# A change to a kernel

A Trainium2 kernel in raw Bass. Each change is traced through the code before it is run; then its result is given, and at the end why.

## The inputs

The reference program's inputs, by name, type and shape:

~~~text
x: float32 [32, 64, 512]
ctx_4096: float32 [32, 64, 512]
pos_BxS2: int32 [32, 64]
mask_BxSxS2_ik0: int32 [32, 64, 64]
L0_xattn_Wq: float32 [512, 4096]
L0_xattn_Wk: float32 [512, 1024]
L0_xattn_Wv: float32 [512, 1024]
L0_xattn_Wo: float32 [4096, 512]
L0_ffn_kernel: float32 [512, 512]
L0_ffn_bias: float32 [512]
~~~

## The kernel

This version passes the check below. Parts that the changes do not touch are left out, as marked.

~~~python
from contextlib import ExitStack
import numpy as np
import concourse.bass as bass
from concourse import mybir
F32 = mybir.dt.float32
F32R = mybir.dt.float32r
BF16 = mybir.dt.bfloat16
FP16 = mybir.dt.float16
I32 = mybir.dt.int32
U32 = mybir.dt.uint32
U8 = mybir.dt.uint8
ALU = mybir.AluOpType
ACT = mybir.ActivationFunctionType
AX = mybir.AxisListType
HALVES = 2
GROUPS = 8
CHUNKS = 2
STEPS = HALVES * GROUPS * CHUNKS
PAIRS = 4 * STEPS
HALF = 8 * GROUPS
WO_RING = 6
LAST = HALVES * GROUPS - 1
QUANT = 20
# ... lines 24 to 29 stand in the diff
ASIDE = (PAIRS - 6, PAIRS - 4)
END = PAIRS + 11
ROWS = slice(0, 64), slice(64, 128)
X_AT = {HALF - 5 + t: 8 + t for t in range(8)}
ROPE_AT = {OPENED: 7} | {HALF - 4 + t: 8 + t for t in range(8)}
FFN_AT = {HALF + 4 + t: t for t in range(8)} | {PAIRS + 1 + t: 8 + t for t in range(8)}
def is_last(n):
    return n > PAIRS and n in FFN_AT
def f_place(f):
    return f % 2 if f >= 8 else 0
# ... lines 40 to 44 left out
def k_step(n):
    if n in (4, 6):
        return (n - 4) // 2
    return n // 4 if 8 <= n < PAIRS and n % 4 == 1 else None
# ... lines 49 to 55 left out
def quant_steps(n):
    parts = quant_parts(n)
    return sum(QUANT * i + PART[c].stop for i, c in parts[-1:]) if parts and parts[-1][1] < len(PART) else (
        QUANT * parts[-1][0] + QUANT if parts else 0)
# ... lines 60 to 76 left out
STREAM = weight_stream()
PLACE = {w[1:]: i for i, w in enumerate(STREAM)}
def streamed(n):
    return [i for i, w in enumerate(STREAM) if w[0] == n]
def lo_on_dve(i):
    _, kind, a, _ = STREAM[i]
# ... lines 83 to 85 left out
def bank_uses():
    out = [("x", T) for T in range(4)] + [("q", 0), ("x", 4), ("q", 1), ("q", 2), ("x", 5), ("q", 3), ("x", 6)]
    out += [("q", 4), ("k", 0)]
    for n in range(OPENED, END):
# ... lines 90 to 99 left out
        if k_step(n):
            out.append(("k", k_step(n)))
# ... lines 102 to 110 left out
BANK = {use: i % PROJ for i, use in enumerate(BANKS)}
# ... lines 112 to 114 left out
def build(nc, x, ctxT, pos, mask, wq, wk, wv, wo, fkT, fbias, table, eye, out):
    ctx = ExitStack()
    with ctx:
        def sb(name, shape, dt):
            return ctx.enter_context(nc.sbuf_tensor(name, shape, dt))
        def pb(name, shape):
            return ctx.enter_context(nc.psum_tensor(name, shape, F32))
        def sem(name):
            return ctx.enter_context(nc.semaphore(name))
# ... lines 124 to 127 left out
        CL, QL = sb("CL", [128, 4, 1024], F32R), sb("QL", [128, 4, 4, 128], F32R)
        KL, UL = sb("KL", [128, 4, 128], F32R), sb("UL", [128, 4, 256], F32R)
        OL = sb("OL", [128, WO_RING, 512], F32R)
        XH, XL = sb("XH", [128, 4, 1024], F32R), sb("XL", [128, 4, 1024], F32R)
        CH = sb("CH", [128, 4, 1024], F32R)
        acc = sb("acc", [128, 8, 512], F32)
        COS, SIN = sb("COS", [128, 1024], F32), sb("SIN", [128, 1024], F32)
        qT = sb("qT", [128, 2, 8, 4, 64], F32)
        kT = sb("kT", [128, 2, 512], F32)
        VS, PS = sb("VS", [128, 2, 8, 256], F32R), sb("PS", [128, 2, 256], F32R)
        QH, KH = sb("QH", [128, 4, 4, 128], F32R), sb("KH", [128, 4, 128], F32R)
        UH, OH = sb("UH", [128, 4, 256], F32R), sb("OH", [128, WO_RING, 512], F32R)
        rawx, rawm = sb("rawx", [128, 2, 512], F32), sb("rawm", [128, 256], F32)
# ... lines 141 to 148 stand in the diff
        F = sb("F", [128, 1024], FP16)
        FS = F, QR[:, 0].rearrange("p k t -> p (k t)").bitcast(FP16)
        FH, FL = ([a[:, 512 * i:512 * i + 512].rearrange("p (k t) -> p k t", k=4) for a in FS] for i in range(2))
        tiny = sb("tiny", [128, 76], F32)
        st6, mv0, ve0, rs0 = tiny[:, 0:6], tiny[:, 6:8], tiny[:, 8:9], tiny[:, 9:10]
        mhalf = tiny[:, 24:26]
        shift_last = tiny[:, 10:11]
        shift = tiny[:, 12:20]
        nmx, rsum, rinv = tiny[:, 12:16], tiny[:, 16:20], tiny[:, 20:24]
        idx = tiny[:, 28:44]
        amax, pw = tiny[:, 44:60], tiny[:, 60:76]
# ... lines 160 to 165 stand in the diff
        d_x = [sem(f"d_x{j}") for j in range(8)]
        d_out = [sem(f"d_out{j}") for j in range(8)]
        d_q, d_u = [sem(f"d_q{h}") for h in range(4)], [sem(f"d_u{g}") for g in range(2)]
        d_o, d_c = [sem(f"d_o{r}") for r in range(WO_RING)], [sem(f"d_c{t}") for t in range(8)]
# ... lines 170 to 178 stand in the diff
        a_ph, a_px, a_ah, a_vh, a_fh, a_w4 = (sem("a_ph"), sem("a_px"), sem("a_ah"), sem("a_vh"), sem("a_fh"),
# ... lines 180 to 190 stand in the diff
                                              sem("g_fb"))
        def freed(use):
            kind, i = use
            if kind == "q" and i in ALONE:
                return v_qs, ALONE.index(i) + 1
            return {"s": (v_pn, i + 1), "x": (v_xl, i + 1), "q": (a_qx, exchanged(i)), "k": (v_ks, i + 1), "v": (v_vl, i + 1),
                    "f": (v_fl, i + 1), "r": (a_cs, 2 * i + 2), "m": (v_fa, i + 1), "w": (a_w4, i + 1)}[kind]
        def lo_made(i):
            return (v_lo if lo_on_dve(i) else g_lo), lo_count(i)
# ... lines 200 to 226 left out
        def psum_high(s, t):
            place = {(0, 0): 3, (0, 1): 0, (0, 2): 1, (0, 3): 2, (1, 0): 0, (1, 1): 1, (1, 2): 2, (1, 3): 3}[s, t]
            a = (pS, pT, pO, pV.rearrange("p b t -> p (b t)"))[place]
            return a.rearrange("p (k t) -> p k t", k=4)
        def scores_place(m):
            return proj[:, BANK["s", m], 0:256] if m in ASIDE else pS[:, 0:256]
        def x_norm(T):
            if T < 4:
                return qT[:, 0].rearrange("p a h t -> p (a h t)")[:, 512 * T:512 * T + 512]
            if T < 6:
                return qT[:, 1].rearrange("p a h t -> p (a h t)")[:, 512 * T - 1024:512 * T - 512]
            return rawx[:, T % 2, :]
        def qx_place(i):
            return t3 if i in (1, 3, PAIRS - 1) else t2
        def kx_place(s):
            return t3 if s else bias
        def xt_place(T):
            return pT[:, :] if T == 7 else proj[:, BANK["x", T], :]
        def x_shift(T):
            return shift_last if T == 15 else shift[:, T:T + 1]
        def on_act(T):
            return T + 1 if T < 8 else 9 if T == 15 else None
        def x_source(T):
            return acc[:, T, :] if T < 8 else rawx[:, T % 2, :]
        def cs_rows(T):
            if T < 2:
                return t3[:, 256 * T:256 * T + 256]
            if T < 4:
                return t2[:, 256 * T - 512:256 * T - 256]
# ... lines 256 to 258 left out
        def cs_turned(T):
            if T >= 8:
                return proj[:, BANK["r", T], 0:256].rearrange("p (k t) -> p k t", k=2)
            where = (pS, pT, pO, pV.rearrange("p b t -> p (b t)"))[min(T, 3)]
# ... lines 263 to 269 left out
        for n in range(FIRST, END):
# ... lines 271 to 282 left out
        for use in rawm_order:
            filled += 32 if use[0] == "mask" else 16
            RAWM_LOADED[use] = filled
        def rawm_freed(use):
# ... lines 287 to 290 left out
            return {"mask": (v_mk, j + 1), "fk": (v_q, QUANT * j + QUANT)}[kind]
# ... lines 292 to 296 left out
        def f_split(f):
            return rawx[:, (f + 1) % 2, :].bitcast(FP16)
        def ffn_halves(f):
            p = proj[:, BANK["m", f], :]
            return [last_half(p, pT, i) for i in range(2)] if f == 15 else [(slice(0, 512), p)]
        block = ctx.enter_context(nc.Block())
        @block.sync
        def _(sp):
            def load_stream(some):
                for i in some:
                    _, kind, a, b = STREAM[i]
                    _, _, raw, src, loaded, _ = weight(kind, a, b)
                    if kind == "q" and a:
                        sp.wait_ge(e_qp, 4 * (2 * a - 1) + b + 1)
                    if kind == "k" and a:
                        sp.wait_ge(e_kp, 2 * a)
                    if kind == "v" and a - a % 2:
                        sp.wait_ge(e_vp, v_count(2 * (a - a % 2) - 3, 3))
                    if kind == "o" and o_late(a, b):
                        sp.wait_ge(e_vp, v_count(STEPS - 3, 3))
                    elif kind == "o" and 4 * a + b >= WO_RING:
                        before = 4 * a + b - WO_RING
                        if before % 4 < 2:
                            sp.wait_ge(e_of, before // 4 + 1)
                        else:
                            sp.wait_ge(e_op, 8 * (before // 4) + 8)
                    if kind == "c" and a >= 16:
                        sp.wait_ge(e_kp, a - 1)
                        sp.wait_ge(e_vp, v_count(a - 4, 3))
                    sp.dma_start(raw, src).then_inc(loaded, 16)
            def load_x(T):
                sp.dma_start(acc[:, T, :], x[T]).then_inc(d_x[T], 16)
            def fk_rows(i):
                return fkT[i // 2][:, 256 * (i % 2):256 * (i % 2) + 256]
            def store(f):
                sp.wait_ge(v_fa, f + 1)
                if f == 15:
                    sp.dma_start(out[f][:, 0:256], acc[:, 7, 0:256]).then_inc(d_out[7], 16)
                    sp.wait_ge(v_fa, f + 2)
                    sp.dma_start(out[f][:, 256:512], acc[:, 7, 256:512]).then_inc(d_out[7], 16)
                    return
                sp.dma_start(out[f], acc[:, f % 8, :]).then_inc(d_out[f % 8], 16)
            def turn_split(f):
                if f:
                    sp.wait_ge(e_fm, f)
                else:
                    sp.wait_ge(e_ct, 16)
# ... lines 344 to 349 stand in the diff
            load_x(2)
            load_x(3)
            load_stream(streamed(-1))
            load_x(4)
            load_x(5)
            load_stream(streamed(0)[:3])
            load_x(6)
            load_x(7)
# ... lines 358 to 369 stand in the diff
                    before = rawm_freed(("mask", m))
                    if before:
                        sp.wait_ge(*before)
                    for i in range(2):
                        sp.dma_start(rawm[64 * i:64 * i + 64, 0:128].rearrange("q (b k) -> q b k", b=2).bitcast(I32),
                                     mask[2 * m:2 * m + 2].rearrange("b q k -> q b k")).then_inc(d_rawm, 16)
                for i, c in quant_parts(n):
                    if c == 6:
                        s, v = rawm_freed(("fk", i))
                        sp.wait_ge(s, v)
                        sp.dma_start(rawm[:, 0:256], fk_rows(i)).then_inc(d_rawm, 16)
                    if c == 14 and i < 7:
                        sp.wait_ge(v_q, QUANT * i + 18)
                        sp.dma_start(F[:, 0:512].bitcast(F32), fk_rows(i + 1)).then_inc(d_fk, 16)
                if n == 8:
                    sp.dma_start(F[:, 0:512].bitcast(F32), fk_rows(0)).then_inc(d_fk, 16)
                if n - 1 in FFN_AT and n - 1 < PAIRS:
                    turn_split(FFN_AT[n - 1])
                if n - 2 in FFN_AT and n - 2 < PAIRS:
                    store(FFN_AT[n - 2])
                if n == 20:
                    sp.wait_ge(g_kr, 1)
                    sp.dma_start(bias[:, :], fbias).then_inc(d_bias, 16)
                j = n - HALF - 7
                if 0 <= j < 8:
                    sp.wait_ge(d_out[j], 16)
                    sp.dma_start(acc[:, j, :], x[8 + j]).then_inc(d_x[j], 16)
            for j in range(8):
                sp.wait_ge(d_out[j], 32 if j < 7 else 48)
        @block.tensor
        def _(pe):
            def three(dst, left, right):
                last = len(left) - 1
                for k, ((lh, ll), (rh, rl)) in enumerate(zip(left, right)):
                    pe.matmul(dst, lh, rh, start=k == 0, stop=False)
                    pe.matmul(dst, lh, rl, start=False, stop=False)
                    made = pe.matmul(dst, ll, rh, start=False, stop=k == last)
                return made
# ... lines 408 to 413 left out
            def turn(dst, src, n):
                for k in range(n):
                    made = pe.transpose(dst[:, 128 * k:128 * k + 128], src[:, 128 * k:128 * k + 128], ident[:, :])
                return made
            def turn_x(T):
                if T == 7:
                    pe.wait_ge(*lo_made(PLACE["c", 0, 2]))
# ... lines 421 to 427 left out
            def turn_f(f):
                b = bank(("f", f))
                pe.wait_ge(v_fn, f + 1)
                turn(proj[:, b], rawx[:, f % 2], 4).then_inc(e_ft, 1)
            def turn_rope(T):
                if T >= 8:
                    bank(("r", T))
                elif T >= 4:
                    pe.wait_ge(a_cs, 2 * T)
                elif T == 3:
                    pe.wait_ge(*lo_made(PLACE["c", 0, 0]))
                v = cs_turned(T)
                pe.wait_ge(d_cs[T % 8], 16 * (T // 8) + 16)
                for k in range(2):
                    made = pe.transpose(v[:, k], cs_rows(T)[:, 128 * k:128 * k + 128], ident[:, :])
                made.then_inc(e_ct, 1)
            def ffn_high(f):
                b = bank(("m", f))
                if f < 8:
                    pe.wait_ge(d_ft, 16 * f + 16)
# ... lines 448 to 454 stand in the diff
            def ffn_low(f):
                if f >= 8:
                    pe.wait_ge(v_fl, f + 1)
                for c, dst in ffn_halves(f):
                    for k in range(4):
                        made = pe.matmul(dst, FL[f_place(f)][:, k], W4[:, k, c], start=False, stop=k == 3)
                    made.then_inc(e_fm, 1)
            def ffn(f):
                if f == 0:
# ... lines 464 to 466 left out
            def project_q(n):
# ... lines 468 to 472 left out
                pe.wait_ge(*lo_made(PLACE["q", s // 2, h]))
# ... lines 474 to 481 left out
            def by_w_low(n):
                pe.wait_ge(*lo_made(PLACE["q", 0, n]))
                for k in range(4):
                    made = pe.matmul(proj[:, BANK["q", n], :], QL[:, n, k], XH[:, k, 0:512], start=False, stop=k == 3)
                made.then_inc(e_qp, 1)
            def project_k(s):
                b = bank(("k", s))
                c = slice(512 * (s % 2), 512 * (s % 2) + 512)
                pe.wait_ge(*lo_made(PLACE["k", s // 2, 0]))
                if s % 16 < 2:
                    for t in range(4):
                        pe.wait_ge(*lo_made(PLACE["c", s, t]))
                three(proj[:, b, :], [(KH[:, k], KL[:, k]) for k in range(4)],
                      [(CH[:, k, c], CL[:, k, c]) for k in range(4)]).then_inc(e_kp, 1)
            def project_v(s, t):
# ... lines 497 to 499 left out
                for G in (s // 2, s // 2 + 1):
                    pe.wait_ge(*lo_made(PLACE["v", G, 0]))
                pe.wait_ge(*lo_made(PLACE["c", s - s % 16 + s % 2, t]))
                three(proj[:, b, 0:256], [(CH[:, k, c], CL[:, k, c]) for k in range(4)],
                      [(UH[:, k, :], UL[:, k, :]) for k in range(4)]).then_inc(e_vp, 1)
            def scores(m):
                s, p = m // 4, m % 4
                pe.wait_ge(g_qr, 4 * s + 4)
                pe.wait_ge(g_kr, s + 1)
                if m in ASIDE:
                    bank(("s", m))
                elif m:
                    pe.wait_ge(v_pn, m - 1 if m - 1 in ASIDE else m)
                else:
                    pe.wait_ge(*lo_made(PLACE["c", 1, 0]))
                v = scores_place(m)
                for hp in range(2):
                    for b in range(2):
                        made = pe.matmul(v[:, 128 * hp + 64 * b:128 * hp + 64 * b + 64],
# ... lines 519 to 552 stand in the diff
                O = [o_place(G, h) for h in range(4)]
                pe.wait_ge(v_al, m + 1)
                if m:
                    pe.wait_ge(v_ac, m)
                if m == PAIRS - 1:
                    pe.wait_ge(v_pn, PAIRS)
                    for i in range(2):
                        c, dst = last_half(pO, pS, i)
                        for h, (oh, ol) in enumerate(O):
                            pe.matmul(dst, AH[:, m % 2, h], oh[:, c], start=h == 0, stop=False)
                            pe.matmul(dst, AH[:, m % 2, h], ol[:, c], start=False, stop=False)
                            made = pe.matmul(dst, AL[:, m % 2, h], oh[:, c], start=False, stop=h == 3)
                        made.then_inc(e_op, 1)
                    return
                if m % 8:
                    for h, (oh, ol) in enumerate(O):
                        pe.matmul(pO[:, :], AH[:, m % 2, h], oh, start=h == 0, stop=False)
                        pe.matmul(pO[:, :], AH[:, m % 2, h], ol, start=False, stop=False)
                        made = pe.matmul(pO[:, :], AL[:, m % 2, h], oh, start=False, stop=h == 3)
                        if m % 8 == 7 and h == 1:
                            made.then_inc(e_of, 1)
                    made.then_inc(e_op, 1)
                    return
                for h, (oh, _) in enumerate(O):
                    pe.wait_ge(a_hi, PLACE["o", G, h] + 1)
                    for a in (AH, AL):
                        pe.matmul(pO[:, :], a[:, m % 2, h], oh, start=h == 0 and a is AH, stop=False)
                for h, (_, ol) in enumerate(O):
                    pe.wait_ge(*lo_made(PLACE["o", G, h]))
                    made = pe.matmul(pO[:, :], AH[:, m % 2, h], ol, start=False, stop=h == 3)
                made.then_inc(e_op, 1)
            def keep_warm(count):
                for _ in range(count):
                    pe.transpose(pT[:, 0:128], ident[:, :], ident[:, :])
# ... lines 587 to 611 left out
            pe.wait_ge(a_hi, PLACE["q", 0, 2] + 1)
# ... lines 613 to 616 left out
            turn_x(5)
            project_q(3)
            turn_rope(5)
            turn_x(6)
            turn_x(7)
            project_k(0)
            turn_rope(6)
            for n in range(OPENED, END):
                m = n - 5
                if 0 <= n < PAIRS:
# ... lines 627 to 634 stand in the diff
                    turn_f(8)
                if n in ROPE_AT:
                    turn_rope(ROPE_AT[n])
                if k_step(n):
                    project_k(k_step(n))
                if v_tile(n):
                    project_v(*v_tile(n))
                for i, c in quant_parts(n - 1):
                    if c == 16:
                        b = bank(("w", i))
                        pe.wait_ge(v_q, QUANT * i + QUANT)
# ... lines 646 to 663 left out
        def _(act):
            def high(some):
                for i in some:
                    hi, _, raw, _, loaded, k = weight(*STREAM[i][1:])
                    act.wait_ge(loaded, 16 * k)
                    act.copy(hi, raw).then_inc(a_hi, 1)
            def to_psum(s, t):
                i = PLACE["c", s, t]
                if (s, t) == (0, 0):
                    act.wait_ge(e_xt, 4)
                elif s and t < 3:
                    act.wait_ge(*lo_made(PLACE["c", 0, t + 1]))
# ... lines 676 to 680 left out
                act.copy(psum_high(s, t), weight("c", s, t)[0].bitcast(F32)).then_inc(a_cp, 1)
            def x_high(T):
# ... lines 683 to 687 left out
                act.copy(XH[:, :, c], xt_place(T).rearrange("p (k t) -> p k t", k=4)).then_inc(a_xh, 1)
            def x_normalise(T):
                _, _, rs = ln_place(T)
                act.wait_ge(v_sh, on_act(T))
                act.activation(x_norm(T), x_source(T), ACT.Identity, bias=x_shift(T), scale=rs).then_inc(a_xn, 1)
            def f_split_high(f):
# ... lines 694 to 698 left out
                act.copy(f_split(f)[:, 0:512], rawx[:, f % 2, :]).then_inc(a_fh, 1)
            def f_high(f):
# ... lines 701 to 705 left out
                act.copy(FH[f_place(f)][:, :, :], proj[:, BANK["f", f], :].rearrange("p (k t) -> p k t", k=4)).then_inc(a_fh, 1)
            def rope(T):
# ... lines 708 to 713 left out
                act.copy(COS[:, c], cs_turned(T)[:, 0, :]).then_inc(a_cs, 1)
                act.copy(SIN[:, c], cs_turned(T)[:, 1, :]).then_inc(a_cs, 1)
            def first_ropes(pair):
                for table, k in ((COS, 0), (SIN, 1)):
                    for T in pair:
                        act.wait_ge(e_ct, T + 1)
                        act.copy(table[:, 128 * T:128 * T + 128], cs_turned(T)[:, k, :]).then_inc(a_cs, 1)
            def v_high(n):
# ... lines 722 to 724 left out
                act.wait_ge(e_vp, v)
                if s >= 2:
                    act.wait_ge(e_pv, 4 * (s - 2) + t + 1)
                for i in range(2):
                    act.copy(VS[ROWS[i], i, 4 * (s % 2) + t, :], proj[ROWS[i], b, 0:256]).then_inc(a_vh, 1)
            def out_high(m):
                act.wait_ge(e_pv, m + 1)
                if m >= 2:
                    act.wait_ge(e_op, m - 1)
# ... lines 734 to 744 stand in the diff
                act.wait_ge(g_qr, {2: 1, 4: 3}.get(i, i))
                t = qx_place(i)
                act.copy(t[0:64, :], proj[64:128, b, :])
                act.copy(t[64:128, :], proj[0:64, b, :]).then_inc(a_qx, 1)
            act.dma_start(acc[:, 0, :], x[0]).then_inc(d_x[0], 16)
            x_normalise(0)
            x_normalise(1)
            x_high(0)
            x_normalise(2)
# ... lines 754 to 759 left out
            high(streamed(0)[:1])
            to_psum(0, 0)
            high(streamed(0)[1:3])
# ... lines 763 to 767 left out
            high(streamed(0)[3:5])
            to_psum(0, 1)
            high(streamed(0)[5:])
# ... lines 771 to 780 left out
            high(streamed(3))
            rope(6)
            for n in range(OPENED, END):
# ... lines 784 to 792 left out
                for i, c in quant_parts(n - 2):
                    if c == 16:
                        d = slice(128 * (i // 2), 128 * (i // 2) + 128)
                        act.wait_ge(e_wt, i + 1)
                        act.copy(W4[:, 2 * (i % 2):2 * (i % 2) + 2, d],
# ... lines 798 to 802 left out
                high(streamed(n))
# ... lines 804 to 814 left out
                if 0 <= m < PAIRS:
                    v4 = scores_place(m).rearrange("p (a k) -> p a k", a=4)
# ... lines 817 to 819 left out
                    for a in range(4):
                        made = act.activation(v4[:, a], v4[:, a], ACT.Exp, bias=nmx[:, a:a + 1],
                                              accum_out=rsum[:, a:a + 1])
                    made.then_inc(a_ex, 1)
                if PAIRS - 1 <= n <= PAIRS + 1:
                    out_high(m - 2)
                if 0 <= m - 1 < PAIRS:
                    for i in range(2):
                        act.wait_ge(a_ph, 2 * (m - 1) + i + 1)
                        act.copy(PS[ROWS[1 - i], i, :], PS[ROWS[i], i, :].bitcast(F32)).then_inc(a_px, 1)
                if 0 <= m - 2 < PAIRS and n < PAIRS - 1:
# ... lines 831 to 836 stand in the diff
                    to_psum(1, 2)
        @block.vector
        def _(dve):
            def statistics(kind, i):
                at = LN[kind, i]
                mv, ve, _ = ln_place(i if kind == "x" else None)
                src, factor = (x_source(i), 1.0) if kind == "x" else (acc[:, i % 8, :], 1024.0)
                if kind == "x":
                    if i < 8:
# ... lines 846 to 854 left out
                dve.tensor_scalar(ve, mv[:, 1:2], 1e-5, 1.0 / factor ** 2, ALU.add, ALU.mult).then_inc(v_stat, 1)
            def last_sums():
                at = LN["f", 15]
                for i in range(2):
                    c, src = last_half(pO, pS, i)
                    dve.wait_ge(e_op, PAIRS + i)
                    dve.tensor_tensor(acc[:, 7, c], src, acc[:, 7, c], ALU.add).then_inc(v_ac, 1)
                    dve.wait_ge(v_ac, PAIRS + i)
                    made = dve.bn_stats(amax[:, 6 * i:6 * i + 6], acc[:, 7, c])
                made.then_inc(v_stat, 1)
                dve.wait_ge(v_stat, 3 * at + 1)
                dve.bn_aggr(mv0, amax[:, 0:12]).then_inc(v_stat, 1)
                dve.wait_ge(v_stat, 3 * at + 2)
                dve.tensor_scalar(ve0, mv0[:, 1:2], 1e-5, 1.0 / 1024.0 ** 2, ALU.add, ALU.mult).then_inc(v_stat, 1)
            def normalise(kind, i):
                mv, _, rs = ln_place(i if kind == "x" else None)
                dve.wait_ge(g_rs, rs_count(kind, i))
                if kind == "x":
                    dve.tensor_scalar(x_norm(i), x_source(i), mv[:, 0:1], rs, ALU.subtract, ALU.mult).then_inc(v_xn, 1)
                    return
                if i == 0:
                    dve.wait_ge(e_xt, 16)
                elif i <= 8:
                    dve.wait_ge(d_ft, 16 * i)
                elif i > 9:
                    dve.wait_ge(e_ft, i - 9)
                dve.tensor_scalar(rawx[:, i % 2, :], acc[:, i % 8, :], mv[:, 0:1], rs, ALU.subtract, ALU.mult).then_inc(v_fn, 1)
            def shift_mean(T):
                mv, _, rs = ln_place(T)
                dve.wait_ge(g_rs, rs_count("x", T))
                dve.tensor_scalar(x_shift(T), mv[:, 0:1], rs, -1.0, ALU.mult, ALU.mult).then_inc(v_sh, 1)
            def x_low(T):
                c = slice(128 * (T % 8), 128 * (T % 8) + 128)
                dve.wait_ge(a_xh, T + 1)
                dve.tensor_tensor(XL[:, :, c], xt_place(T).rearrange("p (k t) -> p k t", k=4),
                                  XH[:, :, c].bitcast(F32), ALU.subtract).then_inc(v_xl, 1)
            def low(i):
                hi, lo, raw, _, _, _ = weight(*STREAM[i][1:])
                if STREAM[i][2:] in IN_PSUM:
                    dve.wait_ge(a_cp, IN_PSUM.index(STREAM[i][2:]) + 1)
                    dve.tensor_tensor(lo, raw, psum_high(*STREAM[i][2:]), ALU.subtract).then_inc(v_lo, 1)
                    return
                dve.wait_ge(a_hi, i + 1)
                dve.tensor_tensor(lo, raw, hi.bitcast(F32), ALU.subtract).then_inc(v_lo, 1)
# ... lines 899 to 902 left out
            def f_split_low(f):
                dve.wait_ge(a_fh, f + 1)
                dve.tensor_tensor(f_split(f)[:, 512:1024], rawx[:, f % 2, :], f_split(f)[:, 0:512],
                                  ALU.subtract).then_inc(v_fl, 1)
            def f_low(f):
                dve.wait_ge(a_fh, f + 1)
                a = f_place(f)
                dve.tensor_tensor(FL[a][:, :, :], proj[:, BANK["f", f], :].rearrange("p (k t) -> p k t", k=4),
                                  FH[a][:, :, :], ALU.subtract).then_inc(v_fl, 1)
# ... lines 912 to 918 left out
                dve.wait_ge(e_fm, f + 1)
                dve.tensor_tensor(acc[:, f % 8, :], proj[:, BANK["m", f], :], acc[:, f % 8, :],
                                  ALU.add).then_inc(v_fa, 1)
            def rotate_k(s):
                dve.wait_ge(e_kp, s + 1)
                if s >= 2:
                    dve.wait_ge(e_qk, 4 * (s - 2) + 4)
                b = BANK["k", s]
                times_cos(b, kT[:, s % 2, :].rearrange("p (a t) -> p a t", t=64), s % 2).then_inc(v_kc, 1)
                if s:
                    dve.wait_ge(g_kr, s)
                    dve.wait_ge(g_qr, 4)
                times_sin(b, kx_place(s), s % 2).then_inc(v_ks, 1)
            def half_sin(b, t, j0, i):
                c = slice(512 * j0, 512 * j0 + 512)
                return dve.tensor_tensor(t[ROWS[i], :], proj[ROWS[1 - i], b, :], SIN[ROWS[1 - i], c], ALU.mult)
            def times_sin(b, t, j0):
                half_sin(b, t, j0, 0)
                return half_sin(b, t, j0, 1)
            def p_scaled(m):
                v4 = scores_place(m).rearrange("p (a k) -> p a k", a=4)
                dve.wait_ge(a_ex, m + 1)
# ... lines 941 to 949 stand in the diff
                                  pV[:, :, :].rearrange("p b (h t) -> p b h t", h=4),
                                  AH[:, m % 2].rearrange("p h (b t) -> p b h t", b=2).bitcast(F32),
                                  ALU.subtract).then_inc(v_al, 1)
            def times_cos(b, dst, j0):
                c = slice(512 * j0, 512 * j0 + 512)
                return dve.tensor_tensor(dst, proj[:, b, :].rearrange("p (a t) -> p a t", t=64),
                                         COS[:, c].rearrange("p (a t) -> p a t", t=64), ALU.mult)
            def query_cos(n):
                dve.wait_ge(e_qp, n + 1)
# ... lines 959 to 962 left out
            def query_sin(n):
                if n > 1:
                    dve.wait_ge(g_qr, n - 1)
# ... lines 966 to 970 left out
            B, g, r, p, w = pT[:, 256:512], pT[:, 256:264], pT[:, 264:272], pw[:, 0:8], amax[:, 0:8]
            A3, B3 = (a.rearrange("p (b k) -> p b k", k=32) for a in (A, B))
            gi, pi = g.bitcast(I32), p.bitcast(I32)
            def each(a):
                return a.unsqueeze(2).broadcast_to([128, 8, 32])
            def quantise(i, step):
                if step:
                    dve.wait_ge(v_q, QUANT * i + step)
# ... lines 979 to 985 left out
                if step == 3:
                    return dve.scalar_tensor_tensor(g, p, 1.5, g, ALU.mult, ALU.is_lt)
                if step == 4:
                    return dve.tensor_scalar(g, g, 2.0 ** -13, 2.0 ** -13, ALU.mult, ALU.add)
                if step == 5:
                    return dve.tensor_tensor(r, p, g, ALU.mult)
                if step == 6:
                    return dve.tensor_scalar(w.bitcast(I32), r.bitcast(I32), -1.0, float(0x79800000), ALU.mult, ALU.add)
# ... lines 994 to 997 left out
                if step == 9:
                    return dve.tensor_tensor(A3, B3, each(w), ALU.mult)
                if step == 10:
                    return dve.tensor_scalar(B, A, 5.0, 2.0, ALU.is_gt, ALU.mult)
                if step in (11, 12):
                    return dve.scalar_tensor_tensor(B, A, (3.5, 2.5)[step - 11], B, ALU.is_gt, ALU.add)
                if step == 13:
                    return dve.tensor_scalar(B, B, 2.0, None, ALU.mult)
                if step in (14, 15, 16, 17):
                    return dve.scalar_tensor_tensor(B, A, (1.75, 1.25, 0.75, 0.25)[step - 14], B, ALU.is_gt, ALU.add)
                if step == 18:
                    return dve.tensor_tensor(B3, B3, each(p), ALU.mult)
                if i:
                    dve.wait_ge(e_wt, i)
                dve.wait_ge(d_rawm, RAWM_LOADED["fk", i])
# ... lines 1013 to 1020 stand in the diff
            dve.wait_ge(v_idx, 1)
            dve.tensor_tensor(pw, idx.bitcast(I32), pw, ALU.add).then_inc(v_idx, 1)
            dve.wait_ge(v_idx, 2)
            dve.tensor_scalar(idx.bitcast(U32), pw, 0.0, 511.0, ALU.max, ALU.min).then_inc(v_idx, 1)
            statistics("x", 1)
            shift_mean(0)
            statistics("x", 2)
            shift_mean(1)
            statistics("x", 3)
# ... lines 1030 to 1037 left out
            low(PLACE["c", 0, 0])
# ... lines 1039 to 1049 left out
            low(PLACE["c", 0, 1])
            query_cos(2)
            x_low(5)
            low(PLACE["c", 0, 2])
            low(PLACE["c", 0, 3])
# ... lines 1055 to 1058 left out
            for n in range(OPENED, END):
                m = n - 5
                if 0 <= n - 9 < PAIRS:
                    o = n - 9
                    j = o % 8
                    dve.wait_ge(e_op, o + 1)
# ... lines 1065 to 1074 left out
                if v_tile(n - 1):
# ... lines 1076 to 1079 left out
                    for i in range(2):
                        made = dve.tensor_tensor(VS[ROWS[1 - i], i, 4 * (s % 2) + t, :], proj[ROWS[i], b, 0:256],
                                                 VS[ROWS[i], i, 4 * (s % 2) + t, :].bitcast(F32), ALU.subtract)
                    made.then_inc(v_vl, 1)
# ... lines 1084 to 1093 left out
                if n == 4:
                    rotate_k(0)
                    low(PLACE["c", 1, 0])
                    turn_mask(0)
                if n == 5:
                    low(PLACE["c", 1, 2])
                if 0 <= n < PAIRS:
                    s, h = n // 4, n % 4
                    dve.wait_ge(e_qp, n + 1)
                    if s >= 2:
                        dve.wait_ge(e_qk, 4 * (s - 2) + 4)
# ... lines 1105 to 1110 left out
                if n == 4:
                    low(PLACE["c", 1, 1])
                if 0 <= m < PAIRS:
                    v = scores_place(m)
                    j = m % 8
                    dve.wait_ge(e_qk, m + 1)
# ... lines 1117 to 1119 left out
                    dve.scalar_tensor_tensor(v3, mk[:, j:j + 1, :].broadcast_to([128, 2, 128]), MASKED, v3,
                                             ALU.mult, ALU.add).then_inc(v_sm, 1)
# ... lines 1122 to 1127 left out
                if n == 5:
                    low(PLACE["c", 1, 3])
                if n == PAIRS - 1:
                    dve.wait_ge(g_kr, STEPS)
                    half_sin(BANK["q", n], qx_place(n), 1, 0)
                if n == PAIRS:
                    half_sin(BANK["q", n - 1], qx_place(n - 1), 1, 1).then_inc(v_qs, 1)
                if n in FFN_AT and FFN_AT[n] == 8:
                    statistics("f", 8)
                if n in X_AT and X_AT[n] >= 8 and X_AT[n] % 4 != 3:
                    normalise("x", X_AT[n])
# ... lines 1139 to 1148 stand in the diff
                    for step in PART[c] if c < len(PART) else ():
                        quantise(i, step).then_inc(v_q, 1)
                if 0 <= m < PAIRS:
# ... lines 1152 to 1157 stand in the diff
                    ffn_add(FFN_AT[n - 2])
                k = mask_at(n)
                if k:
                    turn_mask(k)
                if n in FFN_AT and not is_last(n):
                    f_split_low(FFN_AT[n])
                if n - 1 in FFN_AT and not is_last(n - 1):
                    ffn_add(FFN_AT[n - 1])
                if k_step(n):
                    rotate_k(k_step(n))
        @block.gpsimd
        def _(pool):
            def inverse(kind, i):
# ... lines 1171 to 1173 left out
                if not at:
                    pool.wait_ge(v_const, 1)
# ... lines 1176 to 1179 left out
            def low(i):
                hi, lo, raw, _, _, _ = weight(*STREAM[i][1:])
                pool.wait_ge(a_hi, i + 1)
                pool.tensor_tensor(lo, raw, hi.bitcast(F32), ALU.subtract).then_inc(g_lo, 1)
# ... lines 1184 to 1198 left out
            def rotate_q(i):
# ... lines 1200 to 1202 left out
                if i in ALONE:
                    pool.wait_ge(v_qc, i + 1)
                    pool.wait_ge(v_qs, ALONE.index(i) + 1)
                    pool.tensor_tensor(dst, dst, t[:, :].rearrange("p (a t) -> p a t", t=64),
                                       ALU.subtract).then_inc(g_qr, 1)
                    return
                pool.wait_ge(a_qx, exchanged(i))
                pool.tensor_tensor(t[:, :], t[:, :], SIN[:, 512 * (s % 2):512 * (s % 2) + 512],
                                   ALU.mult).then_inc(g_qs, 1)
                pool.wait_ge(g_qs, exchanged(i))
                pool.wait_ge(v_qc, i + 1)
                pool.tensor_tensor(dst, dst, t[:, :].rearrange("p (a t) -> p a t", t=64), ALU.add).then_inc(g_qr, 1)
            def rotate_k(s):
                pool.wait_ge(v_kc, s + 1)
                pool.wait_ge(v_ks, s + 1)
                pool.tensor_tensor(kT[:, s % 2, :], kT[:, s % 2, :], kx_place(s)[:, :], ALU.subtract).then_inc(g_kr, 1)
# ... lines 1219 to 1226 left out
            low(PLACE["q", 0, 0])
            gather(4)
            inverse_pair(4)
            low(PLACE["q", 0, 1])
            gather(5)
            low(PLACE["q", 0, 2])
            inverse_pair(6)
            low(PLACE["q", 0, 3])
            rotate_q(0)
            gather(6)
            low(PLACE["k", 0, 0])
# ... lines 1238 to 1240 left out
            for n in range(OPENED, END):
# ... lines 1242 to 1248 left out
                lows = [i for i in streamed(n) if not lo_on_dve(i)]
                while n % 8 == 0 and lows and STREAM[lows[0]][1] == "o":
# ... lines 1251 to 1253 left out
                if n == 4:
                    low(PLACE["v", 0, 0])
                    rotate_k(0)
                    low(PLACE["v", 1, 0])
# ... lines 1258 to 1268 left out
                if k_step(n):
                    rotate_k(k_step(n))
# ... lines 1271 to 1275 left out
def kernel(x, ctx_4096, pos_BxS2, mask_BxSxS2_ik0, L0_xattn_Wq, L0_xattn_Wk, L0_xattn_Wv, L0_xattn_Wo,
# ... lines 1277 to 1282 left out
    arrays = {
# ... lines 1284 to 1292 left out
        "fbias": c(np.broadcast_to(np.asarray(L0_ffn_bias)[None, :], (128, 512))),
# ... lines 1294 to 1301 left out
~~~

## The check

Each version is built for the chip and then run in the instruction-level simulator with its race detector on. The run must end, and the outputs must be finite and agree with the reference within bounds. A version can fail by a data race, a semaphore race, a deadlock, NaN or inf, wrong values, a read of memory that it has not written, or a refusal by the build. The simulator fills memory that was never written with NaN and refuses most reads of bytes that still belong to an earlier tile.

## Change 1, to the kernel above

~~~diff
--- before.py
+++ after.py
@@ -24,6 +24,7 @@
 PROJ = 4
 MASKED = -3.0e38
 FIRST = 0
+ONE = 2.0 ** 15
 OPENED = 4
 ALONE = (0, 1, 3, PAIRS - 1)
 IN_PSUM = [(0, 0), (0, 1), (0, 2), (0, 3), (1, 0), (1, 1), (1, 2), (1, 3)]
@@ -141,8 +142,9 @@
         bias = sb("bias", [128, 512], F32)
         AH, AL = sb("AH", [128, 2, 4, 128], F32R), sb("AL", [128, 2, 4, 128], F32R)
         t2, t3 = sb("t2", [128, 512], F32), sb("t3", [128, 512], F32)
-        PL = sb("PL", [128, 2, 256], F32R)
-        sm = sb("sm", [128, 256], F32)
+        PL = sb("PL", [128, 256], F32R)
+        PN, PX = sb("PN", [128, 512], FP16), sb("PX", [128, 4, 128], FP16)
+        PXH, PXL = (PX[:, 2 * i:2 * i + 2].rearrange("p c t -> p (c t)") for i in range(2))
         ident = sb("ident", [128, 128], F32)
         mk = sb("mk", [128, 8, 128], U8)
         W4 = sb("W4", [128, 4, 512], BF16)
@@ -160,6 +162,7 @@
         proj = pb("proj", [128, PROJ, 512])
         pS = pb("pS", [128, 512])
         pT = pb("pT", [128, 512])
+        soft = pT[:, 0:256]
         pV = pb("pV", [128, 2, 256])
         pO = pb("pO", [128, 512])
         d_pos, d_eye, d_fk, d_bias = sem("d_pos"), sem("d_eye"), sem("d_fk"), sem("d_bias")
@@ -170,9 +173,10 @@
         d_k = sem("d_k")
         d_rawx, d_rawm = [sem("d_rawx0"), sem("d_rawx1")], sem("d_rawm")
         d_ft = sem("d_ft")
+        d_pt = sem("d_pt")
         d_cs = [sem(f"d_cs{j}") for j in range(8)]
         e_xt, e_ct, e_qp, e_kp, e_vp = sem("e_xt"), sem("e_ct"), sem("e_qp"), sem("e_kp"), sem("e_vp")
-        e_qk, e_pt, e_pv, e_op = sem("e_qk"), sem("e_pt"), sem("e_pv"), sem("e_op")
+        e_qk, e_pv, e_op = sem("e_qk"), sem("e_pv"), sem("e_op")
         e_ft, e_fm, e_wt = sem("e_ft"), sem("e_fm"), sem("e_wt")
         e_of = sem("e_of")
         a_hi, a_xh, a_cs, a_ex = sem("a_hi"), sem("a_xh"), sem("a_cs"), sem("a_ex")
@@ -180,11 +184,13 @@
                                               sem("a_w4"))
         a_xn = sem("a_xn")
         a_cp = sem("a_cp")
+        a_pn = sem("a_pn")
         a_qx = sem("a_qx")
         v_const, v_idx, v_stat, v_xn, v_fn = sem("v_const"), sem("v_idx"), sem("v_stat"), sem("v_xn"), sem("v_fn")
         v_qs = sem("v_qs")
         v_lo, v_xl, v_qc, v_kc, v_ks = sem("v_lo"), sem("v_xl"), sem("v_qc"), sem("v_kc"), sem("v_ks")
         v_sh = sem("v_sh")
+        v_pd = sem("v_pd")
         v_sm, v_mx, v_ri, v_pn, v_pl, v_al = sem("v_sm"), sem("v_mx"), sem("v_ri"), sem("v_pn"), sem("v_pl"), sem("v_al")
         v_vl, v_ac, v_mk, v_fl, v_fa, v_q = sem("v_vl"), sem("v_ac"), sem("v_mk"), sem("v_fl"), sem("v_fa"), sem("v_q")
         g_lo, g_qs, g_qr, g_kr, g_rs, g_fb = (sem("g_lo"), sem("g_qs"), sem("g_qr"), sem("g_kr"), sem("g_rs"),
@@ -344,6 +350,15 @@
                 sp.wait_ge(a_fh, f + 1)
                 sp.wait_ge(v_fl, f + 1)
                 sp.dma_start(F[:, :].rearrange("p (c t) -> p c t", c=8), f_split(f), transpose=True).then_inc(d_ft, 16)
+            def turn_p(m):
+                if m:
+                    sp.wait_ge(a_ph, 2 * m)
+                    sp.wait_ge(v_pl, m)
+                sp.wait_ge(a_pn, m + 1)
+                sp.wait_ge(v_pd, m + 1)
+                sp.dma_start(PX[:, :, :], PN[:, :], transpose=True).then_inc(d_pt, 16)
+            def in_use(i, n):
+                return n >= 16 and STREAM[i][1] == "o" and STREAM[i][3] >= 2
             sp.dma_start(idx.bitcast(I32), pos).then_inc(d_pos, 16)
             load_x(1)
             sp.dma_start(ident[:, :], eye).then_inc(d_eye, 16)
@@ -358,12 +373,18 @@
             load_stream(streamed(0)[3:])
             for n in range(FIRST, END):
                 if n:
-                    load_stream(streamed(n))
+                    load_stream([i for i in streamed(n) if not in_use(i, n)])
+                if 0 <= n - 6 < PAIRS:
+                    turn_p(n - 6)
+                load_stream([i for i in streamed(n) if in_use(i, n)])
                 if n + 1 in X_AT and X_AT[n + 1] >= 8:
                     T = X_AT[n + 1]
                     sp.wait_ge(e_xt, T - 1)
                     sp.dma_start(rawx[:, T % 2, :], x[T]).then_inc(d_rawx[T % 2], 16)
-                if n - 1 > PAIRS and n - 1 in FFN_AT:
+                if n == PAIRS + 5:
+                    for f in range(8, FFN_AT[n - 1]):
+                        store(f)
+                if n >= PAIRS + 5 and n - 1 in FFN_AT:
                     store(FFN_AT[n - 1])
                 m = mask_at(n)
                 if m is not None:
@@ -448,7 +469,7 @@
                 else:
                     pe.wait_ge(a_fh, f + 1)
                 if f == 15:
-                    pe.wait_ge(v_pl, 2 * PAIRS)
+                    pe.wait_ge(v_pd, PAIRS)
                 for c, dst in ffn_halves(f):
                     for k in range(4):
                         pe.matmul(dst, FH[f_place(f)][:, k], W4[:, k, c], start=k == 0, stop=False)
@@ -519,34 +540,19 @@
                                          qT[:, s % 2, 2 * p + b, 2 * hp:2 * hp + 2, :].rearrange("p h t -> p (h t)"),
                                          kT[:, s % 2, 128 * p + 64 * b:128 * p + 64 * b + 64], start=True, stop=True)
                 made.then_inc(e_qk, 1)
-            def turn_p(m):
-                pe.wait_ge(v_pn, m + 1)
-                if m:
-                    pe.wait_ge(v_pl, 2 * m)
-                else:
-                    pe.wait_ge(*lo_made(PLACE["c", 1, 1]))
-                steps = quant_steps(m + 5)
-                if steps:
-                    pe.wait_ge(v_q, steps)
-                for hp in range(2):
-                    made = pe.transpose(pT[:, 128 * hp:128 * hp + 128], sm[:, 128 * hp:128 * hp + 128],
-                                        ident[:, :])
-                made.then_inc(e_pt, 1)
             def values(m):
                 s, p = m // 4, m % 4
                 G = s // 2
                 j = 4 * (s % 2) + p
                 c = slice(128 * (G % 2), 128 * (G % 2) + 128)
-                pe.wait_ge(v_pl, 2 * m + 2)
-                if not m:
-                    pe.wait_ge(v_const, 3)
+                pe.wait_ge(v_pl, m + 1)
                 pe.wait_ge(a_px, 2 * m + 2)
                 pe.wait_ge(v_vl, v_count(s - 2 * (G % 2), p))
                 if m:
                     pe.wait_ge(v_al, m)
                 for b in range(2):
                     pe.matmul(pV[:, b], VS[:, b, j, c], PS[:, b, :], start=True, stop=False)
-                    made = pe.matmul(pV[:, b], VS[:, b, j, c], PL[:, b, :], start=False, stop=True)
+                    made = pe.matmul(pV[:, b], VS[ROWS[b], b, j, c], PL[ROWS[b], :], start=False, stop=True)
                 made.then_inc(e_pv, 1)
             def project_o(m):
                 G = m // 8
@@ -627,8 +633,6 @@
                     project_q(n)
                 if 0 <= m < PAIRS:
                     scores(m)
-                if 0 <= m - 1 < PAIRS:
-                    turn_p(m - 1)
                 if 0 <= m - 2 < PAIRS:
                     values(m - 2)
                 if n - 1 in FFN_AT and FFN_AT[n - 1] == 8:
@@ -734,11 +738,16 @@
                 act.copy(AH[:, m % 2].rearrange("p h (b t) -> p b h t", b=2),
                          pV[:, :, :].rearrange("p b (h t) -> p b h t", h=4)).then_inc(a_ah, 1)
             def p_high(m):
-                act.wait_ge(e_pt, m + 1)
+                act.wait_ge(d_pt, 16 * m + 16)
                 if m:
                     act.wait_ge(e_pv, m)
                 for i in range(2):
-                    act.copy(PS[ROWS[i], i, :], pT[ROWS[i], 0:256]).then_inc(a_ph, 1)
+                    act.activation(PS[ROWS[i], i, :], PXH[ROWS[i], :], ACT.Copy, scale=1.0 / ONE).then_inc(a_ph, 1)
+            def p_split_high(m):
+                act.wait_ge(v_pn, m + 1)
+                if m:
+                    act.wait_ge(d_pt, 16 * m)
+                act.activation(PN[:, 0:256], soft, ACT.Copy, scale=ONE).then_inc(a_pn, 1)
             def exchange(i):
                 b = BANK["q", i]
                 act.wait_ge(v_qc, i + 1)
@@ -831,6 +840,8 @@
                     out_high(m - 2)
                 if n in FFN_AT and not is_last(n):
                     f_split_high(FFN_AT[n])
+                if 0 <= m < PAIRS:
+                    p_split_high(m)
                 if n == OPENED:
                     rope(ROPE_AT[n])
                 if n == 4:
@@ -941,9 +952,12 @@
                 dve.reciprocal(rinv, rsum).then_inc(v_ri, 1)
                 dve.wait_ge(v_ri, m + 1)
                 if m:
-                    dve.wait_ge(e_pt, m)
-                dve.tensor_tensor(sm.rearrange("p (a k) -> p a k", a=4), v4, rinv.unsqueeze(2).broadcast_to([128, 4, 64]),
+                    dve.wait_ge(a_pn, m)
+                dve.tensor_tensor(soft.rearrange("p (a k) -> p a k", a=4), v4, rinv.unsqueeze(2).broadcast_to([128, 4, 64]),
                                   ALU.mult).then_inc(v_pn, 1)
+            def p_split_low(m):
+                dve.wait_ge(a_pn, m + 1)
+                dve.scalar_tensor_tensor(PN[:, 256:512], soft, ONE, PN[:, 0:256], ALU.mult, ALU.subtract).then_inc(v_pd, 1)
             def out_low(m):
                 dve.wait_ge(a_ah, m + 1)
                 dve.tensor_tensor(AL[:, m % 2].rearrange("p h (b t) -> p b h t", b=2),
@@ -1013,8 +1027,6 @@
                 return dve.scalar_tensor_tensor(D.bitcast(U32), rawm[:, 0:256].bitcast(U32), 0x80000000,
                                                 B.bitcast(U32), ALU.bitwise_and, ALU.bitwise_or)
             dve.memset(mhalf, -0.5).then_inc(v_const, 1)
-            for i in range(2):
-                dve.memset(PL[ROWS[1 - i], i, :].bitcast(F32), 0.0).then_inc(v_const, 1)
             statistics("x", 0)
             dve.wait_ge(d_pos, 16)
             dve.tensor_scalar(pw, idx.bitcast(I32), 0.0, 512.0, ALU.is_lt, ALU.mult).then_inc(v_idx, 1)
@@ -1139,10 +1151,10 @@
                 if n in FFN_AT and not is_last(n):
                     normalise("f", FFN_AT[n])
                 if 0 <= m - 1 < PAIRS:
-                    for i in range(2):
-                        dve.wait_ge(a_ph, 2 * (m - 1) + i + 1)
-                        dve.tensor_tensor(PL[ROWS[i], i, :], pT[ROWS[i], 0:256], PS[ROWS[i], i, :].bitcast(F32),
-                                          ALU.subtract).then_inc(v_pl, 1)
+                    dve.wait_ge(d_pt, 16 * m)
+                    if m > 1:
+                        dve.wait_ge(e_pv, m - 1)
+                    dve.tensor_scalar(PL[:, :], PXL, 1.0 / ONE, None, ALU.mult).then_inc(v_pl, 1)
                 if 0 <= m - 2 < PAIRS and n > PAIRS + 1:
                     out_low(m - 2)
                 for i, c in quant_parts(n):
@@ -1152,6 +1164,8 @@
                     p_scaled(m)
                 if 0 <= m - 2 < PAIRS and n <= PAIRS + 1:
                     out_low(m - 2)
+                if 0 <= m < PAIRS:
+                    p_split_low(m)
                 if n in FFN_AT and FFN_AT[n] == 8:
                     normalise("f", 8)
                 if is_last(n - 2):
~~~

### Trace

1. Hunks, in order (PAIRS = 128, STEPS = 32, HALF = 64, END = 139).
- `ONE = 2**15` is added.
- `PL` shrinks to [128,256] F32R. `sm` goes. `PN` [128,512] FP16, `PX` [128,4,128] FP16 and the views `PXH`, `PXL` are new.
- `soft = pT[:, 0:256]`, in PSUM.
- Semaphores `d_pt`, `a_pn`, `v_pd` are added and `e_pt` is removed.
- SP `turn_p(m)` is a DMA transpose `PN` to `PX`; `in_use` selects late "o" loads.
- SP loop: loads split around `turn_p(n-6)`; tail stores deferred to n = 133.
- `ffn_high(15)` waits `v_pd >= 128`.
- PE `turn_p` is removed. `values` waits `v_pl >= m+1`; the second matmul uses `ROWS[b]`.
- The PE loop call of `turn_p` is removed.
- ACT `p_high` reads `PXH`; `p_split_high` is new, called for m.
- DVE `p_scaled` writes `soft`; `p_split_low` is new.
- The memsets of `PL` are removed.
- DVE writes `PL` from `PXL`; `p_split_low(m)` is called.

2. Space. Per partition: `PL` 2048 to 1024 bytes, `sm` minus 1024, `PN` plus 1024, `PX` plus 1024. The net is 0. PSUM has no new tensor. Semaphores grow by two.

3. Operand legality. `soft` is written as fp32 in PSUM, a 4-byte write. `p_scaled` reads `v4` from PSUM and `rinv` from SBUF; `p_split_low` reads `soft` from PSUM and `PN` from SBUF. Each has one PSUM tensor input. The transpose is 2-byte, issued from SP, into SBUF, 128 partitions, in the Trainium skill's "DMA: Bandwidth & Descriptors" terms for the crossbar. That page also asks for 32-byte alignment; `PL`, `PN`, `PX` have sizes that are multiples of 1024 bytes, so they shift no later tensor off it. `turn_split` and `turn_p` both issue from SP, so they form one stream.

4. Ring of `soft`, `PN`, `PX`. Writers and readers for pair m:
- `soft`: DVE writes after `a_pn >= m`, so ACT has finished reading m-1. ACT reads after `v_pn >= m+1`. DVE reads after `a_pn >= m+1`, so the two reads do not overlap.
- Does the write of `soft` for m follow the DVE read in `p_split_low(m-1)`? `p_scaled(m)` waits `a_ex`, `v_ri >= m+1`, `a_pn >= m`. The reciprocal that raises `v_ri` is issued after `p_split_low(m-1)` on the DVE queue, which is strict FIFO, and its completion is waited for. This is a write after a read on one engine, with a waited later instruction between them.
- `PN[:, 0:256]`: ACT writes after `d_pt >= 16m`. DMA m-1 was issued after `v_pd >= m`, which covers the DVE read as well.
- `PN[:, 256:512]`: DVE writes after `a_pn >= m+1`, and that increment follows `d_pt >= 16m`.
- `PX`: DMA m waits `a_ph >= 2m` and `v_pl >= m`, the readers of m-1. Only one DMA is in flight on `d_pt`, since m waits on consumers of m-1.
For m = 0, 64, 127 the values are 16, 1040, 2048 for `p_high`; all are reachable.

5. `PL`. The write for pair m-1 waits `d_pt >= 16m` and `e_pv >= m-1`, which is `values(m-2)` complete. At m = 1 there is no earlier reader. All 128 rows are written, so the lost memsets leave nothing unread-but-needed. `v_const` now reaches 1, and the printed Pool wait is `v_const >= 1`; the wait for 3 went with `values`.

6. Waits lost with PE `turn_p`: `v_pn`, `v_pl`, `lo_made(PLACE["c", 1, 1])` at m = 0, and `v_q >= quant_steps(m+5)`. All guarded the first write into `pT[:, 0:256]`.
`psum_high(1, 1)` has place 1, the whole of `pT`. It is read by DVE `low(PLACE["c", 1, 1])` at n = 4. The first write of `soft` is `p_scaled(0)` at n = 5 on the same DVE, after the waited reciprocal. The ACT write `to_psum(1, 1)` is ordered by `a_cp`. That place closes. `xt_place(7)` and `cs_turned(1)` are read by `x_low`, `x_high` and the rope copies before the loop; `x_low(7)` is in lines left out.

7. The `v_q` wait. `quantise` works in `B, g, r = pT[:, 256:512], ...`. `pT` is [128,512] fp32, 2 KiB per partition, one bank. The old wait kept DVE's quantise steps out of that bank while PE wrote the other half. The old ACT read of `pT` in `p_high(m)` was followed on DVE by `wait_ge(a_ph, ...)` ahead of the `quantise` calls in the loop, so those steps came after it.
New order on DVE in trip n: `PL` write, `quantise` steps of n, `p_scaled(m)`, possibly `out_low(m-2)`, `p_split_low(m)`. ACT reads `soft` after `v_pn >= m+1`, so quantise steps of trip n were issued before the instruction that raised it. DVE then waits `a_pn >= m+1` in `p_split_low(m)` before any quantise step of trip n+1. Between the two, `out_low` touches `pV` only. ACT's read of `pT` therefore has no DVE access of that bank beside it. The Trainium skill's "PSUM — Partial Sum Buffer" states that disjoint columns of one bank still collide, and this window respects that.

8. PE in `pT` at the tail. `ffn_halves(15)` uses `last_half(p, pT, i)`. The wait `v_pd >= 128` follows the last DVE read of `soft`, which follows the last ACT read through `a_pn`. `keep_warm` writes `pT[:, 0:128]`; its call sites are left out.

9. Matmuls. `VS[ROWS[b], b]` holds the high V; `PL[ROWS[b]]` holds the low P of batch b's keys. This equals the old product, where the other 64 rows were zero. PE order is full-array into `pV[:, 0]`, rows 0-63 into `pV[:, 0]`, full-array into `pV[:, 1]`, rows 64-127 into `pV[:, 1]`. `pV` is one bank. The two row-tile matmuls are separated by a full-array matmul that needs all rows and has its own weight load. The PSUM page names the collision for different row tiles of one tiling mode; these two are not adjacent. Whether the simulator's bank check accepts that separation without a semaphore cannot be read from the printed lines. `start=True` for b = 1 clears bits after group 0 is finished.

10. Values. p in [0,1] times 32768 stays under the fp16 limit of 65504. The high part has 11 bits, and the low part carries the residual. Chunks 0-1 of `PX` are the transposed `PN[:, 0:256]`, matching the old `pT[:, 128*hp:...]` layout.

11. Deadlock. SP `turn_p(m)` stands at n = m+6. It needs `a_pn`, `v_pd` from trip m+5, and `a_ph >= 2m` from trip m+5. A load ahead of it must not need `values(m)` or later. "o" loads with b < 2 wait `e_of` or `e_op` for earlier slots; those with b ≥ 2 from n = 16 are moved behind it. With ring 6, (a, b=0) has before = 4a-6, remainder 2, waiting `e_op >= 8(a-2)+8`, a group already past. (a, b=2) waits `e_of >= a`, from `project_o(8a-1)`, and is the case moved. The trip of each load is set in `weight_stream`, left out. Tail: `FFN_AT[129+t] = 8+t`; n = 133 stores 8, 9, 10, then 11, after `turn_p(127)`; n = 134 to 137 store 12 to 15. Each output is stored once and the `d_out` totals are unchanged. `store(f)` at n-2 waits `v_fa` from DVE trip n-1, which needs no `turn_p` later than `turn_p(n-7)`.

12. Weighing. Every ring in steps 4, 5, 7 and 8 closes on a printed wait. No certain fault is found. The riskiest new accesses are ACT's read of `soft` in the quantise bank, closed by `dve.wait_ge(a_pn, m + 1)`, and the row-tile matmuls into `pV`. Should it fail, a race or bank conflict ranks first and a deadlock in the SP order second. The forecast is a pass.

Verdict before the run: it passes the check (chance of passing: 60 in 100).

### Result

The version failed with a data race.

~~~text
PsumBankConflict: PSUM bank conflict (core 0): PE WRITE(pV) and the earlier PE WRITE(pV) both use PSUM bank 6, partitions 0-31, and nothing orders them: the earlier instruction is PE instruction #224 and engine PE is only synchronized with PE instructions through #182. PSUM collision: two Tensor Engine matmuls from different row tiles (stationary operands at SBUF partitions 0 and 64, tiling mode 64x128) write the same PSUM bank quadrant (partitions 0-127 and 0-127) without ordering. The PE array runs different row tiles of one tiling mode concurrently; on trn2 this is NRT error 1004 (PSUM_COLLISION) at 4 or more fp32 columns per matmul and silently wrong sums at 1-2 columns.
Prior Instruction I-1531 :  PE Matmult out=[dt.float32@pV_set:[[512, 128], [1, 256]]] in=[dt.float32r@PL_set:[[256, 64], [1, 256]], dt.float32r@VS_set:[[4096, 64], [1, 128]]] start_tensor_calc=False stop_tensor_calc=True tile_size=(64, 128) tile_position=(0, 0) 
Current Instruction I-1533 :  PE Matmult out=[dt.float32@pV_set+256:[[512, 128], [1, 256]]] in=[dt.float32r@PL_set+16384:[[256, 64], [1, 256]], dt.float32r@VS_set+264192:[[4096, 64], [1, 128]]] start_tensor_calc=False stop_tensor_calc=True tile_size=(64, 128) tile_position=(64, 0)  update:S[e_pv]++1
~~~

## Trying a fix

PE instruction #224, I-1531, reads `VS` and `PL` at partition 0, tile (0, 0); the current I-1533 reads them at partition 64, tile (64, 0). They are the `PL[ROWS[b], :]` matmuls for b = 0 and b = 1, and `pV` is one bank, 6. The change's `ROWS[b]` line made 64-row tiles of full-array matmuls. Step 9 saw the pair, but the full-array matmul between them is no wait: PE has synchronised only through #182. A repair can make the second tile wait for the first one's completion. Full rows would need zero padding in `PL` again, and the eight PSUM banks are all taken, so a semaphore inside `values` is a small cure. Across pairs, `v_al >= m` already orders the tiles. No other printed matmul uses `ROWS`.

~~~diff
--- before.py
+++ after.py
@@ -178,4 +178,5 @@
         e_xt, e_ct, e_qp, e_kp, e_vp = sem("e_xt"), sem("e_ct"), sem("e_qp"), sem("e_kp"), sem("e_vp")
         e_qk, e_pv, e_op = sem("e_qk"), sem("e_pv"), sem("e_op")
+        e_pl = sem("e_pl")
         e_ft, e_fm, e_wt = sem("e_ft"), sem("e_fm"), sem("e_wt")
         e_of = sem("e_of")
@@ -553,5 +554,9 @@
                 for b in range(2):
                     pe.matmul(pV[:, b], VS[:, b, j, c], PS[:, b, :], start=True, stop=False)
+                    if b:
+                        pe.wait_ge(e_pl, m + 1)
                     made = pe.matmul(pV[:, b], VS[ROWS[b], b, j, c], PL[ROWS[b], :], start=False, stop=True)
+                    if not b:
+                        made.then_inc(e_pl, 1)
                 made.then_inc(e_pv, 1)
             def project_o(m):
~~~

The b = 0 tile raises `e_pl` to m + 1 when it completes, and the b = 1 tile starts only after that. The increment stands earlier in the same queue, so the wait cannot deadlock; the next increment follows the wait. `e_pv` keeps one increment per pair. One semaphore is added. The run stopped near the first pair, so a later race over `soft` or a deadlock in the SP order may still be hidden; the printed waits close those, which favours a pass. Chance of passing: 77 in 100.

The patched version passed the check.

The pass confirms that the missing order between the two tiles was the fault; the patched version was not run on a chip. The patch cures it and keeps the 64-row operands and the small `PL`. It gives up any overlap of the b = 1 tile with the b = 0 tile. No other place needs mending. The forecast's "the printed waits close those" goes too far: the SP order also rests on `weight_stream`, which is left out.

## Why change 1 failed

The Trainium skill's "PSUM — Partial Sum Buffer" gives the rule: different row tiles may not access one bank at the same time, and software must synchronise them. Before the change every matmul into `pV` used all 128 rows, so it had no row tiles.

The page reports error 1004 on trn2 for different row tiles of one tiling mode writing one bank × quadrant at 4 or more fp32 columns per matmul; these matmuls write 256.

The trace in hindsight. Step 9 reached the pair, saw that `pV` is one bank, and then let it go: "these two are not adjacent." It leaned on a matmul in between, while admitting that the printed lines could not show that the check accepts this. The rule it cited has no adjacency clause; it asks software for synchronisation. Step 12 ranked a race or bank conflict first among the possible failures, yet said "No certain fault is found" and that every ring in steps 4, 5, 7 and 8 closes, which leaves step 9 without a closing wait. That should have moved the forecast to a failure.

Step 3's argument from 1024-byte sizes does not show that `PX` itself starts 32-byte aligned. Step 6 said that all the lost waits guarded the first write into `pT[:, 0:256]`; `v_pn` guarded PE's read of `sm`, and `v_pl` and `v_q` guarded later trips. Step 11 said that "o" loads with b < 2 wait `e_of` or `e_op`; their remainders are 2 and 3, so on the ring branch they wait `e_op` only. Step 12 counts step 8 among the rings that close on a printed wait, although step 8 leaves `keep_warm`'s writes into `pT[:, 0:128]` open, since its call sites are left out. None of these slips bears on the failure, and the patched version passed with the lines they concern unchanged.

To carry over. When a change slices matmul operands to start at different partitions, list the PSUM bank and quadrants that each row tile writes. Two row tiles of one tiling mode that write the same bank and quadrant need a semaphore wait or an explicit drain between them, or separate banks or quadrants; another matmul in between does not count as ordering for the check.
